# A change to a kernel

A Trainium2 kernel in Tile for eight cores. Each change is traced through the code before it is run; then its result is given, and at the end why.

## The inputs

From the reference program:

~~~python
kernel_name = 'mk_adaln_d1_jaxref_r4_1663d6'
~~~

The reference program's inputs, by name, type and shape, before any split over the cores:

~~~text
L0_attn_hidden_states: bfloat16 [2, 2048, 512]
L0_attn_in_proj_w: bfloat16 [2048, 512]
L0_attn_conv_w: bfloat16 [1024, 1, 4]
L0_attn_conv_b: bfloat16 [1024]
L0_attn_x_proj_w: bfloat16 [160, 1024]
L0_attn_dt_proj_w: bfloat16 [1024, 128]
L0_attn_dt_proj_b: bfloat16 [1024]
L0_attn_A_log: bfloat16 [1024, 16]
L0_attn_D: bfloat16 [1024]
L0_attn_out_proj_w: bfloat16 [512, 1024]
L0_ffn_factors: bfloat16 [8, 512, 512]
L0_ffn_bias: bfloat16 [512]
L0_c: bfloat16 [2, 512]
L0_wmod: bfloat16 [512, 3072]
~~~

## The kernel

This version passes the check below. Parts that the changes do not touch are left out, as marked.

~~~python
from contextlib import ExitStack
import numpy as np
import concourse.bass as bass
from concourse import mybir
BF = mybir.dt.bfloat16
F32 = mybir.dt.float32
AF = mybir.ActivationFunctionType
ALU = mybir.AluOpType
GROUPS = [list(range(8))]
W8 = ("core_a", "core_b", "hbm")
P = 128
NST = 16
EPS = 1e-5
BIG = 1e37
NCH = 4
TC = 512
H = 256
NG = NCH * NST
WARM = 5
def input_shard_spec():
    return {
        "L0_attn_hidden_states": ("core_a", None, None),
        "L0_attn_x_proj_w": (None, W8),
        "L0_attn_dt_proj_w": (W8, None),
        "L0_attn_dt_proj_b": (W8,),
        "L0_attn_A_log": (W8, None),
        "L0_attn_D": (W8,),
        "L0_attn_out_proj_w": (None, W8),
        "L0_ffn_factors": (None, W8, None),
        "L0_wmod": (None, W8),
    }
def kernel(tc, ins, outs):
    nc = tc.nc
    x = ins["L0_attn_hidden_states"]
    out = outs[0]
    table_np = np.zeros((8, 4), np.float32)
# ... lines 37 to 40 left out
    with ExitStack() as es:
        const = es.enter_context(tc.sbuf_pool(name="const", bufs=1))
        work = es.enter_context(tc.sbuf_pool(name="work", bufs=2))
# ... lines 44 to 52 left out
        def exchange(dst, src, **word):
            while open_colls:
                yield
            open_colls.append(1)
            ncoll[0] += 1
            with tc.collective(replica_groups=GROUPS, shared_outs=[dst], sems=1, stream=f"x{ncoll[0] % 4}") as cc:
                yield
                (recv,) = cc.sems
                inc = cc.remote_dma_broadcast_einops(dst, src, remote_sem=recv, **word)
                cc.wait_inc(recv, inc, acquire=[dst])
            open_colls.pop()
        def gather(dst, src, pat="R p f -> S p R f"):
            return exchange(dst, src, repeat=pat)
        def a2a(dst, src, pat="R p S f -> S p R f"):
            return exchange(dst, src, rearrange=pat)
        def run(g):
            for i, _ in enumerate(g):
                assert i < 200, g.__name__
        zero1 = const.tile([P, 1], F32, name="zero1")
        nc.vector.memset(zero1[:], 0.0)
        warm = const.tile([P, 1], F32, name="warm")
        nc.scalar.activation(warm[:], zero1[:], AF.Silu)
        ones = const.tile([P, P], F32, name="ones")
        nc.gpsimd.memset(ones[:], 1.0)
        ident = const.tile([P, P], BF, name="ident")
        nc.gpsimd.affine_select(out=ident[:], in_=ones[:], pattern=[[1, P]], base=0, channel_multiplier=-1,
                                compare_op=ALU.is_equal, fill=0.0)
        cmod = const.tile([8, P], BF, name="cmod")
        nc.scalar.dma_start(out=cmod[:], in_=ins["L0_c"][:, :].rearrange("b (k p) -> (b k) p", p=P))
        wmod = bcp.tile([P, 4, 384], BF, name="wmod", tag="Ct", bufs=3)
        nc.sync.dma_start(out=wmod[:], in_=ins["L0_wmod"][:, :].rearrange("(k p) n -> p k n", p=P))
        convb = const.tile([8, P], BF, name="convb")
        nc.scalar.dma_start(out=convb[:], in_=ins["L0_attn_conv_b"][:].rearrange("(k p) -> k p", p=P))
        convw = const.tile([P, 8, 4], BF, name="convw")
        nc.scalar.dma_start(out=convw[:], in_=ins["L0_attn_conv_w"][:, :, :].rearrange("(k p) o t -> p k (o t)", p=P))
        winh = work.tile([P, 8, 512], BF, name="winh", tag="WOF", bufs=1)
        w_in = ins["L0_attn_in_proj_w"]
        def load_wh(i, eng=nc.sync):
            eng.dma_start(out=winh[:, 2 * i:2 * i + 2, :],
                              in_=w_in[i * 256:(i + 1) * 256, :].rearrange("(e p) h -> p e h", p=P))
        load_wh(0)
        pid = nc.sync.partition_id()
        q = pid % 4
        win = work.tile([P, 512], BF, name="win", tag="ot", bufs=1)
        xr = [const.tile([P, 512], BF, name=f"xr{c}") for c in range(NCH)]
        def load_x(c):
            nc.sync.dma_start(out=xr[c][:], in_=x[0, bass.ds(q * P + c * TC, P), :])
        xh = const.tile([P, 512], BF, name="xh")
        nc.vector.memset(xh[:], 0.0)
        x4 = x[0].rearrange("(c t) h -> c t h", c=NCH)
        t0 = (q * P + 509) % 512
        load_x(0)
        nc.sync.dma_start(out=xh[0:3, :], in_=x4[0, bass.ds(t0, 3), :])
        nc.sync.dma_start(out=xh[3:12, :], in_=x4[bass.ds((q + 3) // 4, 3), bass.ds(t0, 3), :])
        tab = const.tile([P, 4], F32, name="tab")
        nc.sync.dma_start(out=tab[:], in_=table_dram[bass.ds(pid, 1), :].rearrange("a b -> (a b)").partition_broadcast(P))
        load_x(1)
        load_wh(1)
        load_wh(2)
        wxp0 = const.tile([P, P], BF, name="wxp0")
        nc.sync.dma_start(out=wxp0[:], in_=ins["L0_attn_x_proj_w"][0:P, :])
        wxp1 = const.tile([32, P], BF, name="wxp1")
        nc.sync.dma_start(out=wxp1[:], in_=ins["L0_attn_x_proj_w"][P:160, :])
        nc.sync.dma_start(out=win[:], in_=w_in[bass.ds(pid * P + 1024, P), :])
        dtw = const.tile([P, P], BF, name="dtw")
        nc.sync.dma_start(out=dtw[:], in_=ins["L0_attn_dt_proj_w"][:, :])
        dtb = const.tile([1, P], BF, name="dtb")
        nc.sync.dma_start(out=dtb[:], in_=ins["L0_attn_dt_proj_b"][:].rearrange("(o p) -> o p", o=1))
        alog = const.tile([P, NST], BF, name="alog")
        nc.sync.dma_start(out=alog[:], in_=ins["L0_attn_A_log"][:, :])
        dvec = const.tile([P, 1], BF, name="dvec")
        nc.sync.dma_start(out=dvec[:], in_=ins["L0_attn_D"][:].rearrange("(p o) -> p o", o=1))
        load_x(2)
        load_x(3)
        wout = const.tile([P, 4, P], BF, name="wout")
        nc.sync.dma_start(out=wout[:], in_=ins["L0_attn_out_proj_w"][:, :].rearrange("(k p) e -> p k e", p=P))
        biasr = const.tile([1, 512], BF, name="biasr")
        nc.sync.dma_start(out=biasr[:], in_=ins["L0_ffn_bias"][:].rearrange("(o e) -> o e", o=1))
        epst = const.tile([P, 1], F32, name="epst")
        nc.gpsimd.memset(epst[:], EPS)
        nhalf = const.tile([P, 1], F32, name="nhalf")
        nc.gpsimd.memset(nhalf[:], -0.5)
        onesb = const.tile([16, P], BF, name="onesb")
        S = [const.tile([P, 4, TC + 2], BF, name=f"S{g}") for g in range(2)]
        for g in range(2):
            nc.gpsimd.memset(S[g][:, :, 0:1], 0.0)
        carry = const.tile([P, NST, 2], BF, name="carry")
        nc.gpsimd.memset(carry[:], 0.0)
        nc.gpsimd.memset(onesb[:], 1.0)
        onesr = const.tile([1, TC], BF, name="onesr")
        nc.gpsimd.memset(onesr[:], 1.0)
        def ln_stats(src, rows, on_pool):
            if isinstance(src, list):
                st = small.tile([P, 2, 6], F32, name="st2", bufs=1)
                for i, s_ in enumerate(src):
                    nc.vector.bn_stats(st[:, i, :], s_)
            else:
                st = small.tile([P, 6], F32, name="st")
                nc.vector.bn_stats(st[:rows], src)
            mvt = small.tile([P, 2], F32, name="mvt")
            nc.vector.bn_aggr(mvt[:rows], st[:rows])
            rs = small.tile([P, 1], F32, name="rs")
            if on_pool:
                ve = small.tile([P, 1], F32, name="ve")
                nc.gpsimd.tensor_tensor(out=ve[:rows], in0=mvt[:rows, 1:2], in1=epst[:rows], op=ALU.add)
                nc.gpsimd.tensor_tensor(out=rs[:rows], in0=ve[:rows], in1=nhalf[:rows], op=ALU.pow)
            else:
                lv = small.tile([P, 1], F32, name="ve")
                nc.scalar.activation(lv[:rows], mvt[:rows, 1:2], AF.Ln, bias=epst[:rows])
                nc.scalar.activation(rs[:rows], lv[:rows], AF.Exp, scale=-0.5)
            return mvt, rs
        def normalize(src, rows, dst, st):
            nc.vector.tensor_scalar(out=dst, in0=src, scalar1=st[0][:rows, 0:1], scalar2=st[1][:rows],
                                    op0=ALU.subtract, op1=ALU.mult)
        WTh = [work.tile([P, 4, 512], BF, name=f"WT0{i}", tag=f"WT0{i}", bufs=1) for i in range(2)]
        WTg = work.tile([P, 8, 512], BF, name="WT1", tag="WT1", bufs=1)
        mods = const.tile([P, 6], F32, name="mods")
        modall = const.tile([P, 8, 6], F32, name="modall")
        gmod = gather(modall[:], mods[:])
        next(gmod)
        def transpose_w(src, pool_, tag):
            tp = pool_.tile([P, 512], BF, name="tpw", tag=tag)
            for k in range(4):
                nc.tensor.transpose(tp[:, k * P:(k + 1) * P], src[:, k * P:(k + 1) * P], ident[:])
            return tp
        def make_wt(e):
            pool_, tag = ((psb, "pb2"), (psb, "pb2"), (psb, "pb2"), (psb, "pb2"), (psy, "yp"), (psm, "mm"), (psb, "pb2"), (psb, "pb2"))[e]
            tp = transpose_w(winh[:, e, :], pool_, tag)
            if e == 0:
                nc.vector.tensor_copy(WTh[0][:, e, :], tp[:])
            else:
                nc.scalar.activation(WTh[e // 4][:, e % 4, :], tp[:], AF.Copy)
        def warm_pe(n):
            pw = psm.tile([P, 512], F32, name="pw", tag="mm")
            for _ in range(n):
                nc.tensor.matmul(pw[:], lhsT=ident[:], rhs=xr[0][:], start=True, stop=True)
        ctp = psm.tile([P, 8], BF, name="ctp", tag="mm")
        nc.tensor.transpose(ctp[:], cmod[:], ident[0:8, 0:8])
        csil = const.tile([P, 8], BF, name="csil")
        nc.scalar.activation(csil[:], ctp[:], AF.Silu)
        load_wh(3, nc.scalar)
        cbp = psm.tile([P, 8], BF, name="cbp", tag="mm")
        nc.tensor.transpose(cbp[:], convb[:], ident[0:8, 0:8])
        cbt = const.tile([P, 8], F32, name="cbt")
        nc.vector.tensor_copy(cbt[:], cbp[:])
        modp = psm.tile([P, 3, 2], F32, name="modp", tag="mm")
# ... lines 199 to 206 left out
        convwf = const.tile([P, 32], F32, name="convwf")
        nc.vector.tensor_copy(convwf[:], convw[:].rearrange("p k t -> p (k t)"))
        cdiag = work.tile([P, 32, P], BF, name="cdiag", tag="OR", bufs=1)
        def conv_diag(i):
            nc.gpsimd.affine_select(out=cdiag[:, i:i + 8, :], in_=convwf[:, i:i + 8].unsqueeze(2).to_broadcast([P, 8, P]),
                                    pattern=[[0, 8], [1, P]], base=0, channel_multiplier=-1,
                                    compare_op=ALU.is_equal, fill=0.0)
        xn0 = work.tile([P, 512], BF, name="xn0", bufs=1, tag="xn1")
        mv0 = const.tile([P, 2, 2], F32, name="mv0")
        sts0 = []
        for src in (xh, xr[0]):
            st = small.tile([P, 6], F32, name="st")
# ... lines 219 to 222 left out
        ve0 = const.tile([P, 2], F32, name="ve0")
        nc.gpsimd.tensor_tensor(out=ve0[:], in0=mv0[:, :, 1], in1=epst[:].to_broadcast([P, 2]), op=ALU.add)
        rs0 = const.tile([P, 2], F32, name="rs0")
# ... lines 226 to 231 left out
        st1 = small.tile([P, 6], F32, name="st")
        nc.vector.bn_stats(st1[:], xr[1][:])
        normalize(xr[0][:], P, xn0[:], (mv0[:, 1, :], rs0[:, 1:2]))
        normalize(xh[:], P, xh[:], (mv0[:, 0, :], rs0[:, 0:1]))
        tx = psm.tile([P, 4, P], BF, name="tx", tag="mm")
        for k in range(4):
            nc.tensor.transpose(tx[:, k, :], xn0[:, k * P:(k + 1) * P], ident[:])
        th = psm.tile([P, 4, 12], BF, name="th", tag="po", bufs=1)
        for k in range(4):
            nc.tensor.transpose(th[:, k, :], xh[0:12, k * P:(k + 1) * P], ident[0:12, 0:12])
        mv3 = modall[:].rearrange("p r (j b) -> p (r j) b", b=2)
        mtmp = const.tile([P, 24], F32, name="mtmp")
        nc.vector.tensor_scalar(out=mtmp[:], in0=mv3[:, :, 0], scalar1=tab[:, 0:1], scalar2=None, op0=ALU.mult)
        m = const.tile([P, 24], F32, name="m")
        nc.vector.scalar_tensor_tensor(out=m[:], in0=mv3[:, :, 1], scalar=tab[:, 1:2], in1=mtmp[:], op0=ALU.mult, op1=ALU.add)
        ca1 = const.tile([P, 4], F32, name="ca1")
        nc.vector.tensor_scalar(out=ca1[:], in0=m[:, 4:8], scalar1=1.0, scalar2=None, op0=ALU.add)
        sa, sb = m[:, 0:4], m[:, 12:16]
        w = P + 3
        hTs = {(c,): const.tile([P, 4, 1, w], BF, name=f"hT{c}") for c in range(NCH)}
        def modulate(eng_scalar, dst, src, k):
            if eng_scalar:
                nc.scalar.activation(dst, src, AF.Identity, scale=ca1[:, k:k + 1], bias=sa[:, k:k + 1])
            else:
                nc.vector.tensor_scalar(out=dst, in0=src, scalar1=ca1[:, k:k + 1], scalar2=sa[:, k:k + 1], op0=ALU.mult, op1=ALU.add)
        hal = const.tile([P, 4, 12], F32, name="hal")
        def halo(c):
            nc.vector.tensor_tensor(out=hTs[(c,)][:, :, 0, 0:3], in0=hal[:, :, 3 * c:3 * c + 3], in1=sa.unsqueeze(2).to_broadcast([P, 4, 3]), op=ALU.add)
# ... lines 260 to 263 left out
        halo(0)
        nc.vector.tensor_scalar(out=h0[:, :, 0, 0:3], in0=h0[:, :, 0, 0:3], scalar1=tab[:, 2:3], scalar2=None, op0=ALU.mult)
        make_wt(4)
        make_wt(5)
        XPT = const.tile([P, 8, 160], BF, name="XPT")
        xp_my = const.tile([P, 160], BF, name="xp_my")
        tpx = psm.tile([P, 160], BF, name="tpx", tag="po", bufs=1)
        nc.tensor.transpose(tpx[:, 0:P], wxp0[:], ident[:])
        nc.tensor.transpose(tpx[:, P:160], wxp1[:], ident[0:32, 0:32])
        nc.vector.tensor_copy(xp_my[:], tpx[:])
        make_wt(6)
        make_wt(7)
        mv1 = small.tile([P, 2], F32, name="mvt")
        nc.vector.bn_aggr(mv1[:], st1[:])
        UA, GA, DL, BC = [None] * NCH, [None] * NCH, [None] * NCH, [None] * NCH
        def deint(ap):
            return ap.rearrange("p t (j two) -> p t two j", two=2)
        def par_out(ap):
            return ap.rearrange("p t (two j) -> p t two j", two=2)
        def inproj(chs, e, ):
            nt = len(chs)
            pp = psm.tile([P, nt, w], F32, name="ph", tag="mm")
            for k in range(4):
                nc.tensor.matmul(pp[:], lhsT=WTh[e // 4][:, e % 4, k * P:(k + 1) * P], rhs=hTs[chs][:, k, :, :], start=(k == 0), stop=(k == 3))
            return pp
        def evac_h(chs, e, pp, dve):
            hp = work.tile([P, len(chs), w], BF, name=f"hp{len(chs)}", bufs=3)
            if dve:
                nc.vector.tensor_copy(hp[:], pp[:])
            else:
                nc.scalar.activation(hp[:], pp[:], AF.Copy)
            return hp
        def conv(chs, e, hp, pool_, tag):
            pc = pool_.tile([P, len(chs), P], F32, name="pc", tag=tag)
            for t in range(4):
                nc.tensor.matmul(pc[:], lhsT=cdiag[:, e * 4 + t, :], rhs=hp[:, :, t:t + P], start=(t == 0), stop=(t == 3))
            return pc
        def evac_u(u, e, pc, silu):
            nc.scalar.activation(par_out(u[:, e]), deint(pc[:]), AF.Silu if silu else AF.Identity, bias=cbt[:, e:e + 1])
        def send_tile(nt, name):
            return work.tile([P, 8, nt, P], BF, name=name, tag=f"ugs{nt}", bufs=3 - nt)
        def recv_tile(nt, name):
            return const.tile([P, 8, nt, P], BF, name=name)
        step = [-1]
        po_held = [0]
        def short(shape, dt_, name):
            po_free = 0 <= step[0] < 38
            return psm.tile(shape, dt_, name=name, tag="po" if po_free else "mm", bufs=1 if po_free else 3)
        def fl(t):
            return t[:].rearrange("p r t f -> p r (t f)")
        def xproj(chs, u):
            nt = len(chs)
            dl = work.tile([P, nt * P], BF, name="dl", bufs=1)
            bc = work.tile([32, nt * P], BF, name="bc", bufs=1)
            pd = psm.tile([P, nt, P], F32, name="pd", tag="mm")
            for e in range(8):
                nc.tensor.matmul(pd[:], lhsT=XPT[:, e, 0:P], rhs=u[:, e], start=(e == 0), stop=(e == 7))
            pb = psm.tile([32, nt, P], F32, name="pb", tag="mm")
            for e in range(8):
                nc.tensor.matmul(pb[:], lhsT=XPT[:, e, P:160], rhs=u[:, e], start=(e == 0), stop=(e == 7))
            yield
            nc.scalar.activation(dl[:], pd[:].rearrange("p t f -> p (t f)"), AF.Copy)
            nc.scalar.activation(bc[:], pb[:].rearrange("p t f -> p (t f)"), AF.Copy)
            yield dl, bc
        def send_dl_bc(chs, dl, bc, apart=0):
            nt = len(chs)
            DLt = recv_tile(nt, f"DL{chs[0]}")
            yield from gather(fl(DLt), dl[:])
            for t, c in enumerate(chs):
                DL[c] = DLt[:, :, t, :]
            for _ in range(apart):
                yield
            BCd = nc.dram_tensor(f"BC{chs[0]}", [32, nt * 2, 8, 64], BF)
            yield from gather(BCd[:, :, :, :], bc[:].rearrange("p (t j) -> p t j", j=64), "R p t j -> S p t R j")
            for t, c in enumerate(chs):
                BC[c] = BCd[:, 2 * t:2 * t + 2, :, :].rearrange("n t r j -> n t (r j)")
        def send_u(chs, u):
            Ut = recv_tile(len(chs), f"U{chs[0]}")
            yield from a2a(fl(Ut), fl(u))
            for t, c in enumerate(chs):
                UA[c] = Ut[:, :, t, :]
        def send_g(chs, gt):
            Gt = recv_tile(len(chs), f"G{chs[0]}")
            yield from a2a(fl(Gt), fl(gt))
            for t, c in enumerate(chs):
                GA[c] = Gt[:, :, t, :]
        def front_now(chs, u, px, side):
# ... lines 351 to 353 left out
            for e in range(11):
                if e < 8:
                    hp = evac_h(chs, e, pps.pop(e), True)
                    if e < 6:
                        pps[e + 2] = inproj(chs, e + 2)
# ... lines 359 to 361 left out
                if 1 <= e < 9:
                    evac_u(u, e - 1, pcs.pop(e - 1), True)
                if e >= 3 and px is not None:
                    i = e - 3
                    nc.tensor.matmul(px[:, 0, 0:P], lhsT=XPT[:, i, 0:P], rhs=u[:, i], start=(i == 0), stop=(i == 7))
        c0, c1 = (0,), (1,)
        sts, xns = {}, {}
        gX = gather(XPT[:], xp_my[:])
        run(gX)
        def ln_late(c, e):
            if e == 0:
                sts[c] = ln_stats(xr[c][:], P, True)
            else:
                xns[c] = work.tile([P, 512], BF, name=f"xn{c}", tag=f"xn{c % 2}", bufs=1)
                normalize(xr[c][:], P, xns[c][:], sts[c])
        txs = {}
        def turn(c):
            txs[c] = psm.tile([P, 4, P], BF, name="tx", tag="mm")
            for k in range(4):
                nc.tensor.transpose(txs[c][:, k, :], xns[c][:, k * P:(k + 1) * P], ident[:])
        def side0(e):
            if e == 0:
                rs1 = small.tile([P, 1], F32, name="rs")
                ve1 = small.tile([P, 1], F32, name="ve")
# ... lines 386 to 399 left out
        px = psy.tile([P, 2, TC], F32, name="px", tag="yp")
        front_now(c0, u0, px, side0)
        dl0 = work.tile([P, P], BF, name="dl", bufs=1)
        bc0 = work.tile([32, P], BF, name="bc", bufs=1)
        nc.scalar.activation(dl0[:], px[:, 0, 0:P], AF.Copy)
        for i in range(8):
            nc.tensor.matmul(px[0:32, 1, 0:P], lhsT=XPT[:, i, P:160], rhs=u0[:, i], start=(i == 0), stop=(i == 7))
# ... lines 407 to 409 left out
        aneg = const.tile([P, NST], F32, name="aneg")
        tp = psm.tile([P, P], BF, name="tpd", tag="mm")
        nc.tensor.transpose(tp[:], dtw[:], ident[:])
        dtwt = const.tile([P, P], BF, name="dtwt")
        nc.vector.tensor_copy(dtwt[:], tp[:])
        dvf = const.tile([P, 1], F32, name="dvf")
        ddiag = const.tile([P, P], BF, name="ddiag")
        cb1 = m[:, 16:20]
        gvs = {}
        def constants():
            nc.gpsimd.tensor_copy(dvf[:], dvec[:])
            nc.gpsimd.tensor_tensor(out=ddiag[:], in0=ident[:], in1=dvf[:].to_broadcast([P, P]), op=ALU.mult)
            nc.vector.tensor_scalar(out=m[:, 16:20], in0=m[:, 16:20], scalar1=1.0, scalar2=None, op0=ALU.add)
            yield
            sg, ab = {}, {}
            gs = (("ga", m[:, 8:12]), ("gb", m[:, 20:24]))
            for nm, g_ in gs:
                sg[nm] = const.tile([P, 4], F32, name=nm + "s")
                nc.vector.tensor_scalar(out=sg[nm][:], in0=g_, scalar1=0.0, scalar2=2.0, op0=ALU.is_ge, op1=ALU.mult)
                ab[nm] = const.tile([P, 4], F32, name=nm + "a")
                nc.vector.scalar_tensor_tensor(out=ab[nm][:], in0=g_, scalar=-1.0, in1=g_, op0=ALU.mult, op1=ALU.max)
            yield
            for nm, _ in gs:
                nc.vector.tensor_scalar(out=ab[nm][:], in0=ab[nm][:], scalar1=0.25, scalar2=None, op0=ALU.max)
            yield
            for nm, _ in gs:
                gvs[nm] = const.tile([P, 4], F32, name=nm + "v")
                nc.vector.scalar_tensor_tensor(out=gvs[nm][:], in0=sg[nm][:], scalar=-1.0, in1=ab[nm][:], op0=ALU.add, op1=ALU.mult)
            yield
        def pview(ap):
            return ap.rearrange("p r (t j) -> p t r j", t=2)
        chunk = [dict() for _ in range(NCH)]
        def prep(c):
            d = chunk[c]
            while DL[c] is None:
                yield
            DLv = pview(DL[c])
            dt = work.tile([P, 2, TC], F32, name="dt")
            e1 = work.tile([P, 2, TC], F32, name="e1", bufs=1)
            def v_():
                pd = short([P, TC], F32, "pdt")
                nc.tensor.matmul(pd[:], lhsT=dtb[:], rhs=onesr[:], start=True, stop=False)
                nc.tensor.matmul(pd[:], lhsT=dtwt[:], rhs=DLv[:, v_.par], start=False, stop=True)
                return pd
            def plus(par, v):
                nc.vector.scalar_tensor_tensor(out=dt[:, par, :], in0=v[:], scalar=0.0, in1=e1[:, par, :], op0=ALU.max, op1=ALU.add)
            def cut():
                if c > 0:
                    dcol = small.tile([P, 2], F32, name="dcol", bufs=2)
                    nc.vector.tensor_copy(dcol[:, 0:1], dt[:, 0, H:H + 1])
                    nc.vector.tensor_copy(dcol[:, 1:2], dts[:, H:H + 1])
                    ab = small.tile([P, 2, NST], BF, name="abx", bufs=2)
                    for i in range(2):
                        nc.scalar.activation(ab[:, i, :], aneg[:], AF.Exp, scale=dcol[:, i:i + 1])
                    d["ab"] = ab
                nc.vector.memset(dt[:, 0, H:H + 1], BIG)
                nc.vector.memset(dts[:, H:H + 1], BIG)
            if c == 0:
# ... lines 468 to 472 left out
                dtu = work.tile([P, 2, TC], BF, name="dtu")
                dts = work.tile([P, TC], F32, name="dts")
                U = pview(UA[c])
                for par in range(2):
                    e1p = e1[:, par, :]
                    nc.scalar.activation(e1p, e1p, AF.Exp, scale=-1.0)
                    nc.scalar.activation(e1p, e1p, AF.Ln, bias=1.0)
                    plus(par, vs[par])
# ... lines 481 to 486 left out
                return
            if True:
                v_.par = 0
                v = v_()
# ... lines 491 to 498 left out
                yield
                nc.scalar.activation(e1[:], e1[:], AF.Exp, scale=-1.0)
                v_.par = 0
                v = v_()
# ... lines 503 to 515 left out
            dts = work.tile([P, TC], F32, name="dts")
            nc.vector.tensor_tensor(out=dts[:], in0=dt[:, 0, :], in1=dt[:, 1, :], op=ALU.add)
            while UA[c] is None:
                yield
            U = pview(UA[c])
            dtu = work.tile([P, 2, TC], BF, name="dtu")
# ... lines 522 to 525 left out
        def send_wg():
            tp = psm.tile([P, 512], BF, name="tpw", tag="po", bufs=1)
            for k in range(4):
                nc.tensor.transpose(tp[:, k * P:(k + 1) * P], win[:, k * P:(k + 1) * P], ident[:])
            wt_my = work.tile([P, 512], BF, name="wt_my", tag="xn2", bufs=1)
            nc.vector.tensor_copy(wt_my[:], tp[:])
            run(gather(WTg[:], wt_my[:]))
        gconst = constants()
        def side1(e):
            if e in (1, 2):
                ln_late(e + 1, 1)
            if 3 <= e < 7:
                next(gconst)
            if e == 6:
                next(pg0)
            if e == 7:
                send_wg()
                halo(2)
                halo(3)
        u1 = send_tile(1, "u1")
        pg0 = prep(0)
        front_now(c1, u1, None, side1)
        nc.scalar.preload_act_table_set("natural_log_exp_and_others")
        nc.scalar.activation(aneg[:], alog[:], AF.Exp)
# ... lines 550 to 553 left out
        def prep_q0(c):
            d = chunk[c]
            bs = small.tile([16, TC], BF, name="bs", bufs=1)
            nc.sync.dma_start(out=bs[:], in_=BC[c][0:16, 0, :])
            cs = small.tile([16, TC], BF, name="cs", bufs=1)
            nc.sync.dma_start(out=cs[:], in_=BC[c][16:32, 0, :])
            yield
            yield
            d["c0"] = small.tile([16, 1], BF, name="c0", bufs=2)
            nc.gpsimd.tensor_copy(d["c0"][:], cs[:, H:H + 1])
            bcm = small.tile([16, TC], BF, name="bcm", bufs=1)
# ... lines 565 to 567 left out
            while po_held[0]:
                yield
            pq = short([P, TC], F32, "pq")
            nc.tensor.matmul(pq[:], lhsT=onesb[:], rhs=bcm[:], start=True, stop=True)
            q0 = work.tile([P, TC], BF, name="q0")
            nc.scalar.activation(q0[:], pq[:], AF.Copy)
            yield
            nc.gpsimd.tensor_tensor(out=q0[:], in0=q0[:], in1=d["dtu"][:, 0, :], op=ALU.mult)
            d["q0"] = q0
            yield
        def seam(c):
            d = chunk[c]
            vv = small.tile([P, NST], BF, name="vv", bufs=1)
            nc.gpsimd.tensor_tensor(out=vv[:], in0=d["ab"][:, 0, :], in1=carry[:, :, 1], op=ALU.mult)
            yield
            yield
            tv = psm.tile([NST, P], BF, name="tv", tag="mm")
            nc.tensor.transpose(tv[:], vv[:], ident[:])
            d["vT"] = small.tile([NST, P], BF, name="vT", bufs=1)
            yield
            nc.scalar.activation(d["vT"][:], tv[:], AF.Copy)
            yield
        def silu_run(*tiles):
            for t_ in tiles:
                f = t_[:].rearrange("p e t f -> p (e t f)")
                nc.scalar.activation(f, f, AF.Silu)
            nc.scalar.preload_act_table_set("natural_log_exp_and_others")
        raw = [()]
        wts = {}
        def front(chs):
            nt = len(chs)
            hT = hTs[chs]
            prev = None
            for k in range(5):
                cur = None
                if k < 4:
                    cur = psm.tile([P, nt, P], BF, name="tph", tag="mm")
                    for t, c in enumerate(chs):
                        nc.tensor.transpose(cur[:, t, :], xns[c][:, k * P:(k + 1) * P], ident[:])
                if k > 0:
                    modulate(1, hT[:, k - 1, :, 3:w], prev[:], k - 1)
                prev = cur
                yield
            u = send_tile(nt, f"u{chs[0]}")
# ... lines 612 to 632 left out
            yield
            yield from send_dl_bc(chs, dl, bc)
            yield from send_u(chs, u)
        def send1():
            dl, bc = next(xg1)
            yield
            yield from send_dl_bc(c1, dl, bc, 2)
            yield
            yield
            yield from send_u(c1, u1)
        def gates(chs):
            gt = send_tile(2, f"g{chs[0]}")
            prev = None
            for e in range(9):
                if e > 0:
                    nc.scalar.activation(par_out(gt[:, e - 1]), deint(prev[:]), AF.Copy)
                if e == 8:
                    break
                pp = prev = psm.tile([P, 2, P], F32, name="pg", tag="mm")
                for t, c in enumerate(chs):
                    for k in range(4):
                        nc.tensor.matmul(pp[:, t, :], lhsT=WTg[:, e, k * P:(k + 1) * P], rhs=hTs[(c,)][:, k, 0, 3:w], start=(k == 0), stop=(k == 3))
                yield
            wts.setdefault("gates", []).append(1)
            if len(wts["gates"]) == 2:
                wts["gates_done"] = 1
            raw[0] = (gt,)
            while raw[0]:
                yield
            yield from send_g(chs, gt)
        def out_prep():
            def po_free():
                while po_held[0]:
                    yield
            fac = work.tile([P, 4, 512], BF, name="fac", bufs=1)
            for i in range(2):
                nc.sync.dma_start(out=fac[64 * i:64 * i + 64], in_=ins["L0_ffn_factors"][4 * i:4 * i + 4, :, :].rearrange("r p e -> p r e"))
            id2 = const.tile([P, 64], BF, name="id2")
            nc.gpsimd.tensor_tensor(out=id2[:], in0=ident[:, 0:64], in1=ident[:, 64:P], op=ALU.add)
            WOF = work.tile([P, 12, 512], BF, name="WOF", tag="WOF", bufs=1)
            WO, WF = WOF[:, 0:8], WOF[:, 8:12]
            wts.update(WO=WO, WF=WF)
            dg = work.tile([P, 4, P], F32, name="dg", bufs=1)
            for k in range(4):
                nc.vector.tensor_scalar(out=dg[:, k, :], in0=ident[:], scalar1=gvs["gb"][:, k:k + 1], scalar2=None, op0=ALU.mult)
            for _ in range(7):
                yield
            yield from po_free()
            pf = short([64, 512], F32, "pf")
            for r in range(4):
                nc.tensor.matmul(pf[:], lhsT=id2[:], rhs=fac[:, r, :], start=(r == 0), stop=(r == 3))
            wf_my = work.tile([64, 512], BF, name="wf_my", tag="xn0", bufs=1)
            nc.scalar.activation(wf_my[:], pf[:], AF.Copy, scale=float(8 ** -0.5))
            yield
            WFd = nc.dram_tensor("WFd", [8, 64, 512], BF)
            yield from gather(WFd[:, :, :], wf_my[:], "R p f -> S R p f")
            yield from po_free()
            rp = short([P, 512], F32, "rp")
            for k in range(4):
                nc.tensor.matmul(rp[:, k * P:(k + 1) * P], lhsT=ones[:], rhs=dg[:, k, :], start=True, stop=True)
            brow = work.tile([P, 512], BF, name="gbrow", bufs=1)
            nc.scalar.activation(brow[:], rp[:], AF.Copy)
            yield
            while "gates_done" not in wts:
                yield
            WR = work.tile([P, 8, 512], BF, name="WR", tag="WT1", bufs=1)
            yield from gather(WR[:], wout[:].rearrange("p k e -> p (k e)"))
            nc.sync.dma_start(out=WF, in_=WFd[:, :, :].rearrange("(k t) p e -> (t p) k e", t=2))
            dga = const.tile([P, 4, P], BF, name="dga")
            for k in range(4):
                nc.vector.tensor_scalar(out=dga[:, k, :], in0=ident[:], scalar1=gvs["ga"][:, k:k + 1], scalar2=None, op0=ALU.mult)
            for _ in range(4):
                yield
            prev = None
            for e in range(9):
                cur = None
                if e < 8:
                    cur = psm.tile([P, 512], F32, name="two", tag="mm")
                    for k in range(4):
                        nc.tensor.matmul(cur[:, k * P:(k + 1) * P], lhsT=WR[:, e, k * P:(k + 1) * P], rhs=dga[:, k, :], start=True, stop=True)
                if e:
                    nc.scalar.activation(WO[:, e - 1, :], prev[:], AF.Copy)
                prev = cur
                yield
            wts["ready"] = 1
            br = const.tile([1, 512], BF, name="br")
            nc.gpsimd.tensor_tensor(out=br[:], in0=biasr[:], in1=brow[0:1, :], op=ALU.mult)
            for k in range(4):
                nc.gpsimd.tensor_tensor(out=WF[:, k, :], in0=WF[:, k, :], in1=brow[:], op=ALU.mult)
                yield
            wts.update(br=br)
        def send_y(c):
            YR = work.tile([P, 8, P], BF, name="YR")
            yield from a2a(YR[:], chunk[c]["ys"][:])
            for _ in range(0 if c == NCH - 1 else 2):
                yield
            chunk[c]["YR"] = YR
        late = []
        def out_phase(c):
            while "YR" not in chunk[c] or "ready" not in wts:
                yield
            YR = chunk[c]["YR"]
            last = c == NCH - 1
            if last:
                pos = [psm.tile([P, H], F32, name=f"po{i}", tag=t_, bufs=n_) for i, (t_, n_) in enumerate((("po", 1), ("mm", 3)))]
            else:
                po = psm.tile([P, 512], F32, name="po", tag="mm" if c == 1 else "po", bufs=3 if c == 1 else 1)
                pos = [po[:, 0:H], po[:, H:TC]]
            if not last:
                nc.tensor.matmul(po[:], lhsT=ident[:], rhs=xr[c][:], start=True, stop=False)
                for e in range(8):
                    nc.tensor.matmul(po[:], lhsT=YR[:, e, :], rhs=wts["WO"][:, e, :], start=False, stop=(e == 7))
            else:
                for i in range(2):
                    nc.tensor.matmul(pos[i][:], lhsT=ident[:], rhs=xr[c][:, i * H:(i + 1) * H], start=True, stop=False)
                for i in range(2):
                    for e in range(8):
                        nc.tensor.matmul(pos[i][:], lhsT=YR[:, e, :], rhs=wts["WO"][:, e, i * H:(i + 1) * H], start=False, stop=(e == 7))
            if last:
                warm_pe(6)
            yield
            yield
            mvt, rs = ln_stats([p_[:] for p_ in pos] if last else po[:], P, not last)
            if not last:
                nm = small.tile([P, 1], F32, name="nm")
                nc.gpsimd.tensor_tensor(out=nm[:], in0=mvt[:, 0:1], in1=rs[:], op=ALU.mult)
                nc.gpsimd.tensor_tensor(out=nm[:], in0=zero1[:], in1=nm[:], op=ALU.subtract)
            yield
            yield
            xn2 = [work.tile([P, H], BF, name=f"xn2{i}", bufs=1) for i in range(2)]
            for i in range(2):
                if last:
                    normalize(pos[i][:], P, xn2[i][:], (mvt, rs))
                else:
                    nc.scalar.activation(xn2[i][:], po[:, i * H:(i + 1) * H], AF.Identity, scale=rs[:], bias=nm[:])
            yield
            yield
            h2 = [work.tile([P, 2, P], BF, name=f"h2{i}", bufs=1) for i in range(2)]
            for i in range(2):
                tp = psm.tile([P, 2, P], BF, name="tp2", tag="mm")
                for k in range(2):
                    nc.tensor.transpose(tp[:, k, :], xn2[i][:, k * P:(k + 1) * P], ident[:])
                for k in range(2):
                    c1_, s1_ = cb1[:, 2 * i + k:2 * i + k + 1], sb[:, 2 * i + k:2 * i + k + 1]
                    if last and i:
                        nc.vector.tensor_scalar(out=h2[i][:, k, :], in0=tp[:, k, :], scalar1=c1_, scalar2=s1_, op0=ALU.mult, op1=ALU.add)
                    else:
                        nc.scalar.activation(h2[i][:, k, :], tp[:, k, :], AF.Identity, scale=c1_, bias=s1_)
            yield
            if not last:
                OR = work.tile([P, 8, 512], BF, name="OR", tag=("OR", "WT1", "OR")[c], bufs=1)
            def store(cols, eng=nc.sync):
                for b in range(2):
                    eng.dma_start(out=out[b, c * TC:(c + 1) * TC, cols].rearrange("(q p) h -> p q h", p=P), in_=OR[:, 4 * b:4 * b + 4, cols])
            def ffn(cols):
                nc.tensor.matmul(po[:, cols], lhsT=onesb[0:1, :], rhs=wts["br"][:, cols], start=False, stop=False, skip_group_check=True)
                for k in range(4):
                    nc.tensor.matmul(po[:, cols], lhsT=h2[k // 2][:, k % 2, :], rhs=wts["WF"][:, k, cols], start=False, stop=(k == 3), skip_group_check=True)
            while "br" not in wts:
                yield
            if not last:
                cols = slice(0, 512)
                ffn(cols)
                yield
                ot = work.tile([P, 512], BF, name="ot", bufs=1)
                nc.scalar.activation(ot[:], po[:], AF.Copy)
                yield from gather(OR[:], ot[:])
                yield
                if c == NCH - 2:
                    late.append(lambda: store(cols, nc.scalar))
                else:
                    store(cols)
                return
            ots = []
            for i in range(2):
                cols = slice(i * H, (i + 1) * H)
                nc.tensor.matmul(pos[i][:], lhsT=onesb[0:1, :], rhs=wts["br"][:, cols], start=False, stop=False, skip_group_check=True)
                for k in range(4):
                    nc.tensor.matmul(pos[i][:], lhsT=h2[k // 2][:, k % 2, :], rhs=wts["WF"][:, k, cols], start=False, stop=(k == 3), skip_group_check=True)
                ots.append(work.tile([P, H], BF, name="oth", bufs=2))
                if i:
                    nc.vector.tensor_copy(ots[i][:], pos[i][:])
                else:
                    nc.scalar.activation(ots[i][:], pos[i][:], AF.Copy)
            ORs = [work.tile([P, 8, H], BF, name=f"OR{i}", tag=f"WT0{i}", bufs=1) for i in range(2)]
            for i in range(2):
                run(gather(ORs[i][:], ots[i][:]))
            for i in range(2):
                for b in range(2):
                    nc.sync.dma_start(out=out[b, c * TC:(c + 1) * TC, i * H:(i + 1) * H].rearrange("(q p) h -> p q h", p=P),
                                      in_=ORs[i][:, 4 * b:4 * b + 4, :])
            yield
        Bts, Cts, As, Bs, Zs, yps, cbs = {}, {}, {}, {}, {}, {}, {}
        def load_b(k):
            if 2 * k < NG:
                c, n = divmod(2 * k, NST)
                Bts[k] = bcp.tile([P, 2, 2, TC], BF, name="Bt", tag="Bt")
                nc.sync.dma_start(out=Bts[k][:], in_=BC[c][n:n + 2].partition_broadcast(P))
        def load_c(k):
            if 2 * k < NG:
                c, n = divmod(2 * k, NST)
                Cts[k] = bcp.tile([P, 2, 2, TC], BF, name="Ct", tag="Ct", bufs=3)
                nc.sync.dma_start(out=Cts[k][:], in_=BC[c][16 + n:18 + n].partition_broadcast(P))
        def exps(g):
            if g >= NG:
                return
            c, n = divmod(g, NST)
            d = chunk[c]
            assert "dt" in d, (g, [t[1].__name__ for t in tasks])
            a01 = scp.tile([P, 2, TC], BF, name="a01", bufs=6)
            for t in ([slice(0, 1), slice(1, 2)] if g == 0 else [slice(0, 2)]):
                nc.scalar.activation(a01[:, t], d["dt"][:, t], AF.Exp, scale=aneg[:, n:n + 1])
            a2 = scp.tile([P, TC], F32, name="a2", bufs=5)
            nc.scalar.activation(a2[:], d["dts"][:], AF.Exp, scale=aneg[:, n:n + 1])
            As[g] = (a01, a2)
        def input_b(g):
            if g >= NG:
                return
            c, n = divmod(g, NST)
            b = scp.tile([P, 2, TC], BF, name="b")
            nc.vector.tensor_tensor(out=b[:], in0=chunk[c]["dtu"][:], in1=Bts[g // 2][:, g % 2], op=ALU.mult)
            Bs[g] = b
        def input_p(g):
            if g >= NG:
                return
            b = Bs[g]
            pr = scp.tile([P, TC], BF, name="pr", bufs=2)
            nc.vector.tensor_tensor(out=pr[:], in0=As[g][0][:, 1, :], in1=b[:, 0, :], op=ALU.mult)
            pb2 = psb.tile([P, TC], F32, name="pb2")
            nc.tensor.matmul(pb2[:], lhsT=ident[:], rhs=b[:, 1, :], start=True, stop=False)
            if g >= NST:
                nc.tensor.matmul(pb2[:, H:H + 1], lhsT=ident[:], rhs=cbs[g // 4][:, g % 4:g % 4 + 1], start=False, stop=False, skip_group_check=True)
            nc.tensor.matmul(pb2[:], lhsT=ident[:], rhs=pr[:], start=False, stop=True)
            Bs[g] = pb2
        def scan(g):
            c, n = divmod(g, NST)
            s = S[n // 4 % 2]
            a2 = As[g][1]
            pb2 = Bs.pop(g)
            nc.vector.tensor_tensor_scan(out=s[:, n % 4, 1:TC + 1], data0=a2[:], data1=pb2[:],
                                         initial=s[:, n % 4, 0:1], op0=ALU.mult, op1=ALU.add)
        def outputs(g):
# ... lines 875 to 877 left out
            z = scp.tile([P, 2, TC], BF, name="z", bufs=4)
# ... lines 879 to 882 left out
            w_ = scp.tile([P, TC], BF, name="w")
# ... lines 884 to 891 left out
            if g % 4 == 0 and NST <= g + 4 < NG:
                k = (g + 4) // 4
                n4 = 4 * k % NST
                cbs[k] = small.tile([P, 4], BF, name="cb", bufs=3)
                nc.gpsimd.tensor_tensor(out=cbs[k][:], in0=chunk[4 * k // NST]["ab"][:, 1, n4:n4 + 4], in1=carry[:, n4:n4 + 4, 1], op=ALU.mult)
            Zs[g] = z
        def accumulate(g):
# ... lines 899 to 902 left out
            if n == 0:
                yps[c] = psy.tile([P, 2, TC], F32, name="yp")
                for par in range(2):
                    nc.tensor.matmul(yps[c][:, par, :], lhsT=ddiag[:], rhs=d["U"][:, par], start=True, stop=False)
                nc.tensor.matmul(yps[c][:, 0, :], lhsT=ident[:], rhs=d["q0"][:], start=False, stop=False)
            if n == 8 and c > 0:
                nc.tensor.matmul(yps[c][:, 0, H:H + 1], lhsT=d["vT"][:], rhs=d["c0"][:], start=False, stop=False, skip_group_check=True)
            z = Zs.pop(g)
            for par in (1, 0):
                nc.tensor.matmul(yps[c][:, par, :], lhsT=ident[:], rhs=z[:, par, :], start=False, stop=(n == NST - 1))
        def finish_y(c):
            ys = work.tile([P, 8, P], BF, name="ys", bufs=1)
            ysv = ys[:].rearrange("p r (j t) -> p t r j", t=2)
            ypv = yps[c][:].rearrange("p t (r j) -> p t r j", j=64)
            if c < NCH - 1:
                nc.vector.tensor_tensor(out=ysv, in0=ypv, in1=pview(GA[c]), op=ALU.mult)
            else:
                for par in (1, 0):
                    nc.vector.tensor_tensor(out=ysv[:, par], in0=ypv[:, par], in1=pview(GA[c])[:, par], op=ALU.mult)
            chunk[c]["ys"] = ys
        LAG = 3
        tasks = []
        TASKS = [
# ... lines 926 to 1004 left out
~~~

## The check

Each version is built for the chip and then run in the instruction-level simulator with its race detector on. The run must end, and the outputs must be finite and agree with the reference within bounds. A version can fail by a data race, a semaphore race, a deadlock, NaN or inf, wrong values, a read of memory that it has not written, or a refusal by the build. The simulator fills memory that was never written with NaN and refuses most reads of bytes that still belong to an earlier tile. Tile gives a tile its slot at its first write; tiles of one tag take their slots in the order in which the code first writes them, while other ready work may be reordered; a deadlock over slots is found when the kernel is built. The race detector takes semaphore waits and drains, with what follows from them, as order. Queue order serves between TensorE's matmuls and transposes, except in the row-tile case below; on another engine it does not order a compute instruction's write after an earlier compute instruction's read, whatever the distance. It also counts as data races, when nothing orders them, two engines on one PSUM bank and 32-partition quadrant, reads included; two matmuls from different row tiles of one tiling mode into one bank and quadrant; and two Pool instructions in which different Q7 cores both read or both write the same 16 partitions, the cores being counted from each operand's start partition. A wait on an engine's compute instruction covers its earlier compute instructions. Most reads of SBUF or PSUM bytes last written under another tensor's name are refused, padding included.

## Change 1, to the kernel above

~~~diff
--- before.py
+++ after.py
@@ -126,8 +126,8 @@
         load_x(3)
         wout = const.tile([P, 4, P], BF, name="wout")
         nc.sync.dma_start(out=wout[:], in_=ins["L0_attn_out_proj_w"][:, :].rearrange("(k p) e -> p k e", p=P))
-        biasr = const.tile([1, 512], BF, name="biasr")
-        nc.sync.dma_start(out=biasr[:], in_=ins["L0_ffn_bias"][:].rearrange("(o e) -> o e", o=1))
+        biasr = const.tile([4, P], BF, name="biasr")
+        nc.sync.dma_start(out=biasr[:], in_=ins["L0_ffn_bias"][:].rearrange("(k p) -> k p", p=P))
         epst = const.tile([P, 1], F32, name="epst")
         nc.gpsimd.memset(epst[:], EPS)
         nhalf = const.tile([P, 1], F32, name="nhalf")
@@ -672,53 +672,60 @@
             WOF = work.tile([P, 12, 512], BF, name="WOF", tag="WOF", bufs=1)
             WO, WF = WOF[:, 0:8], WOF[:, 8:12]
             wts.update(WO=WO, WF=WF)
-            dg = work.tile([P, 4, P], F32, name="dg", bufs=1)
+            dgs = {}
+            for nm in ("ga", "gb"):
+                dgs[nm] = const.tile([P, 4, P], BF, name=nm + "dg")
+            def diag(nm):
+                for k in range(4):
+                    nc.vector.tensor_scalar(out=dgs[nm][:, k, :], in0=ident[:], scalar1=gvs[nm][:, k:k + 1], scalar2=None, op0=ALU.mult)
+            diag("gb")
+            for _ in range(7):
+                yield
+            yield from po_free()
+            pf = short([P, 4, 64], F32, "pf")
             for k in range(4):
-                nc.vector.tensor_scalar(out=dg[:, k, :], in0=ident[:], scalar1=gvs["gb"][:, k:k + 1], scalar2=None, op0=ALU.mult)
-            for _ in range(7):
-                yield
+                for r in range(4):
+                    nc.tensor.matmul(pf[:, k, :], lhsT=fac[:, r, k * P:(k + 1) * P], rhs=id2[:], start=(r == 0), stop=(r == 3))
+            wf_my = work.tile([P, 512], BF, name="wf_my", tag="xn0", bufs=1)
+            nc.scalar.activation(wf_my[:, 0:256], pf[:].rearrange("p k i -> p (k i)"), AF.Copy, scale=float(8 ** -0.5))
+            yield
+            WFR = work.tile([P, 8, 256], BF, name="WFR", tag="fac", bufs=1)
+            yield from gather(WFR[:], wf_my[:, 0:256])
             yield from po_free()
-            pf = short([64, 512], F32, "pf")
-            for r in range(4):
-                nc.tensor.matmul(pf[:], lhsT=id2[:], rhs=fac[:, r, :], start=(r == 0), stop=(r == 3))
-            wf_my = work.tile([64, 512], BF, name="wf_my", tag="xn0", bufs=1)
-            nc.scalar.activation(wf_my[:], pf[:], AF.Copy, scale=float(8 ** -0.5))
-            yield
-            WFd = nc.dram_tensor("WFd", [8, 64, 512], BF)
-            yield from gather(WFd[:, :, :], wf_my[:], "R p f -> S R p f")
-            yield from po_free()
-            rp = short([P, 512], F32, "rp")
-            for k in range(4):
-                nc.tensor.matmul(rp[:, k * P:(k + 1) * P], lhsT=ones[:], rhs=dg[:, k, :], start=True, stop=True)
-            brow = work.tile([P, 512], BF, name="gbrow", bufs=1)
-            nc.scalar.activation(brow[:], rp[:], AF.Copy)
+            tb = short([P, 4], BF, "tb")
+            nc.tensor.transpose(tb[:], biasr[:], ident[0:4, 0:4])
+            biasc = const.tile([P, 4], BF, name="biasc")
+            nc.scalar.activation(biasc[:], tb[:], AF.Copy)
             yield
             while "gates_done" not in wts:
                 yield
             WR = work.tile([P, 8, 512], BF, name="WR", tag="WT1", bufs=1)
             yield from gather(WR[:], wout[:].rearrange("p k e -> p (k e)"))
-            nc.sync.dma_start(out=WF, in_=WFd[:, :, :].rearrange("(k t) p e -> (t p) k e", t=2))
-            dga = const.tile([P, 4, P], BF, name="dga")
-            for k in range(4):
-                nc.vector.tensor_scalar(out=dga[:, k, :], in0=ident[:], scalar1=gvs["ga"][:, k:k + 1], scalar2=None, op0=ALU.mult)
+            diag("ga")
             for _ in range(4):
                 yield
+            br = const.tile([1, 512], BF, name="br")
             prev = None
-            for e in range(9):
+            for e in range(14):
                 cur = None
-                if e < 8:
+                if e < 13:
                     cur = psm.tile([P, 512], F32, name="two", tag="mm")
                     for k in range(4):
-                        nc.tensor.matmul(cur[:, k * P:(k + 1) * P], lhsT=WR[:, e, k * P:(k + 1) * P], rhs=dga[:, k, :], start=True, stop=True)
-                if e:
-                    nc.scalar.activation(WO[:, e - 1, :], prev[:], AF.Copy)
+                        if e < 8:
+                            lhsT = WR[:, e, k * P:(k + 1) * P]
+                        elif e < 12:
+                            lhsT = WFR[:, 2 * (e - 8):2 * (e - 8) + 2, k * 64:(k + 1) * 64]
+                        else:
+                            lhsT = biasc[:, k:k + 1]
+                        nc.tensor.matmul(cur[0:1 if e == 12 else P, k * P:(k + 1) * P], lhsT=lhsT,
+                                         rhs=dgs["ga" if e < 8 else "gb"][:, k, :], start=True, stop=True)
+                if 0 < e < 13:
+                    nc.scalar.activation(WOF[:, e - 1, :], prev[:], AF.Copy)
+                elif e == 13:
+                    nc.scalar.activation(br[:], prev[0:1, :], AF.Copy)
                 prev = cur
-                yield
-            wts["ready"] = 1
-            br = const.tile([1, 512], BF, name="br")
-            nc.gpsimd.tensor_tensor(out=br[:], in0=biasr[:], in1=brow[0:1, :], op=ALU.mult)
-            for k in range(4):
-                nc.gpsimd.tensor_tensor(out=WF[:, k, :], in0=WF[:, k, :], in1=brow[:], op=ALU.mult)
+                if e == 8:
+                    wts["ready"] = 1
                 yield
             wts.update(br=br)
         def send_y(c):
~~~

### Trace

1. The diff, hunk by hunk.
- `biasr` goes from [1, 512] to [4, P] BF in `const`; its DMA view becomes `"(k p) -> k p"`.
- `dg` (F32, `work`) gives way to two BF const tiles, `gadg` and `gbdg`, filled by `diag(nm)` on VectorE.
- `pf` becomes [P, 4, 64] F32 through `short`, with the operands swapped: `fac` stationary, `id2` moving.
- `wf_my` becomes [P, 512] under tag `xn0`, with only columns 0:256 written and sent.
- The DRAM tensor `WFd` and its later load into `WF` go. `WFR` [P, 8, 256] under tag `fac` is the new gather destination.
- `rp` and `brow` go; `tb` [P, 4] BF in PSUM and `biasc` [P, 4] come.
- `dga` gives way to `diag("ga")`.
- The `two` loop grows from 9 to 14 trips, writing all of `WOF` and then `br`. The Pool multiplies go, and `ready` is set inside the loop.

2. `biasr`. Row k, column p holds bias[128k+p]. The only other reader was the removed Pool multiply. `nc.tensor.transpose(tb[:], biasr[:], ident[0:4, 0:4])` has K=4 and gives `tb[p,k]` = bias[128k+p]. The PSUM output is BF, like the input, and each row has 4 elements, an even dense run. The Trainium skill's PSUM page says a transpose of 2-byte elements writes pairs as whole words; two aligned pairs lose nothing. ScalarE reads BF from PSUM into `biasc`, and all 128x4 elements are written.

3. `diag`. `gvs["gb"]` is written in `constants()` before `out_prep` used it for the old `dg`, and the read stays at the same place in the code. `dgs["gb"][p,k,j]` is gb[128k+p] for j=p, else 0. `diag("ga")` sits where the `dga` loop was. Could the two tiles share a slot, being assigned to a dict entry? They have different names, `gadg` and `gbdg`, and no other printed tile uses either. The same form, `sg[nm] = const.tile(..., name=nm + "s")`, keeps two tiles live together in the passing code, so names separate them.

4. `pf`. For k=0, r=0..3: lhsT `fac[:, r, 0:128]` is [128, 128] and rhs `id2` is [128, 64], so out[e,i] is the sum over p with p mod 64 = i of fac[p,r,e]. Partitions 0..63 carry factors 0..3 and 64..127 carry 4..7, so four accumulations add all eight factors. Trip k=3 ends at column 511. The tile takes 4*64*4 = 1024 bytes, inside one bank. Does the start at k=1 damage k=0? That start clears written-bits of the bank and not data, and group k=0 ended at r=3, so nothing accumulates onto it again. The groups run one after another, which is the safe case.

5. `wf_my`. ScalarE writes 0:256 from a [P, 4, 64] view flattened to 256, with scale 8^-0.5. The gather reads exactly `wf_my[:, 0:256]`. Columns 256:512 are unwritten, but nothing reads them. Tag `xn0` has the 1024-byte row of the earlier [P, 512] BF tiles.

6. `WFR` and tag `fac`. `fac` takes 4*512*2 = 4096 bytes; `WFR` takes 8*256*2 = 4096. With `bufs=1`, `WFR` needs `fac` released. The readers of `fac` are the 16 `pf` matmuls, all issued before the gather. Is there a cycle? The send needs `wf_my`, which needs `pf`, which needs `fac`; none of these needs `WFR`.
Could a fast peer write `WFR` while this core still reads `fac`? The destination is declared in `shared_outs=[dst]`, and Tile collectives carry ready signals for which peers wait. `WR` on tag `WT1` and the `OR` tiles reuse slots in that way. The local reads then follow `cc.wait_inc(recv, inc, acquire=[dst])`.

7. The gather's default pattern puts source R's [P, 256] at `WFR[p, R, :]`, so `WFR[e, R, 64k+i]` is row 64R+i, column 128k+e. The number of exchanges in `out_prep` stays at two, so the stream rotation by `ncoll[0] % 4` is unchanged. `open_colls` still admits one at a time.

8. The loop by hand.
- e=0: `cur` from `WR[:, 0]` with `gadg`; no evacuation.
- e=1: `WOF[:, 0]` from the tile of e=0.
- e=8: lhsT `WFR[:, 0:2, 64k:64k+64]`, [128, 2, 64], 128 stationary columns; column 64t+i is global row 64t+i. `WOF[:, 7]` is written, then `ready` is set. All eight slices of `WO` are thus issued before `out_phase` may read them.
- e=9: `WOF[:, 8]`, which is `WF[:, 0]`. The old load put row 128k+64t+p at partition 64t+p of `WF[:, k]`, the same place.
- e=11: `WFR[:, 6:8]`, the last pair in bounds. e=12: `WOF[:, 11]`, the last of twelve slices.
- e=12 also computes `cur[0:1, 128k:128k+128]` from `biasc[:, k:k+1]`, giving bias times gb.
- e=13: no new tile; `br` from `prev[0:1, :]`, all 512 columns written by four matmuls. Then `wts.update(br=br)`.

9. Legality. The [128, 2, 64] stationary operand steps one row in dim 0; its later dims step 256 and 1 elements inside the partition: offset at most 7*256+255 = 2047 of a 2048-element row. The skill's SBUF page takes partitions from dim 0 and makes every later dim an element step along the partition, which this obeys. No printed matmul uses a two-free-dim lhsT, though moving operands with several dims are common. The Trainium skill does not forbid it. M=1 at e=12 starts at partition 0; matmul outputs are F32 and inputs BF throughout.

10. `ready` versus `br`. `out_phase` now starts at most one yield earlier and reads `WF` only behind `while "br" not in wts`. That flag is set after `WOF[:, 11]` and `br` are issued. It comes 14 yields after the loop starts, against 13 before; its effect on the left-out task schedule is not visible, but the guard itself still holds.

11. Slots of tag `mm` (3). Could five more `two` tiles meet a pinned tile and deadlock? Each `two` tile is read by one ScalarE copy on the next trip, and that copy needs no later `mm` tile. `out_phase(0)` pins `po`, not `mm`; `out_phase(1)` pins one `mm` slot until `ffn`, leaving two that always drain. `ffn` needs `br`, whose tile was issued earlier. No cycle closes in the printed lines. Tag `po` is taken by `pf` and `tb` where `pf` and `rp` took it, with the same `po_free` waits.

12. Races. `WOF` is written by ScalarE only, where a DMA and Pool wrote it before; its readers are TensorE matmuls ordered by Tile. The evacuation at trip e reads `prev`'s bank while `cur` is in another slot, hence another bank. Space falls: `dg` (2048 bytes), `gbrow` and `dga` go, while two 1024-byte tiles and a small `biasc` come.

13. Weighing. Numerically, gb is rounded to BF as `brow` was, the diagonal products are taken in F32 and rounded once; no zero meets an unwritten value. The riskiest access is the remote write into `WFR` over `fac`, closed by `shared_outs=[dst]` with the `wait_inc` acquire. What remains open is the builder's acceptance of the three-dim stationary operand, which nothing printed refuses. The forecast is a pass.

Verdict before the run: it passes the check (chance of passing: 80 in 100).

### Result

The version was refused by the build.

~~~text
AssertionError: matmul: the stationary operand (lhsT) lowers to [[2048, 128], [256, 2], [1, 64]], which must be a [K, M] pattern with exactly one free dimension (got 3 dims including the partition dim); slice or rearrange lhsT so its free dims merge (the compiler back end: "RHS AP can only have one free dimension")
~~~

## Why change 1 failed

Another version passed the same check. Against the failing version:

~~~diff
--- before.py
+++ after.py
@@ -710,15 +710,17 @@
                 cur = None
                 if e < 13:
                     cur = psm.tile([P, 512], F32, name="two", tag="mm")
+                    rhs = dgs["ga" if e < 8 else "gb"]
                     for k in range(4):
+                        cols = slice(k * P, (k + 1) * P)
                         if e < 8:
-                            lhsT = WR[:, e, k * P:(k + 1) * P]
+                            nc.tensor.matmul(cur[:, cols], lhsT=WR[:, e, cols], rhs=rhs[:, k, :], start=True, stop=True)
                         elif e < 12:
-                            lhsT = WFR[:, 2 * (e - 8):2 * (e - 8) + 2, k * 64:(k + 1) * 64]
+                            for t in range(2):
+                                nc.tensor.matmul(cur[64 * t:64 * t + 64, cols], lhsT=WFR[:, 2 * (e - 8) + t, k * 64:(k + 1) * 64],
+                                                 rhs=rhs[:, k, :], start=True, stop=True)
                         else:
-                            lhsT = biasc[:, k:k + 1]
-                        nc.tensor.matmul(cur[0:1 if e == 12 else P, k * P:(k + 1) * P], lhsT=lhsT,
-                                         rhs=dgs["ga" if e < 8 else "gb"][:, k, :], start=True, stop=True)
+                            nc.tensor.matmul(cur[0:1, cols], lhsT=biasc[:, k:k + 1], rhs=rhs[:, k, :], start=True, stop=True)
                 if 0 < e < 13:
                     nc.scalar.activation(WOF[:, e - 1, :], prev[:], AF.Copy)
                 elif e == 13:
~~~

The fault is the stationary operand at trips e=8 to 11: `lhsT = WFR[:, 2 * (e - 8):2 * (e - 8) + 2, k * 64:(k + 1) * 64]`. `WFR` is [P, 8, 256], so a partition row holds 2048 elements. The slice keeps 2 blocks with step 256 and 64 elements with step 1. The inner run covers 64 elements and the next block starts 256 elements after this one starts, so the two free dims cannot merge. The pattern is the message's `[[2048, 128], [256, 2], [1, 64]]`.

The deciding rule comes from the message: lhsT must be a [K, M] pattern with exactly one free dimension. The Trainium skill's SBUF page lets a general operand carry several later dims. The first such matmul, e=8 with k=0, is likely the one refused; the message names no trip.

The repair's loop `for t in range(2)` takes `WFR[:, 2 * (e - 8) + t, k * 64:(k + 1) * 64]`, one run of 64, and writes `cur[64 * t:64 * t + 64, cols]`. Row 64t+i holds the value that column 64t+i of the refused operand would have given, so this is a cure with the same arithmetic. The first and last branches only restate the other matmuls.

On a chip. The build refuses this version, so no program exists and nothing reaches a chip.

The trace in hindsight. Step 9 went wrong. It wrote down the exact pattern, later dims stepping "256 and 1 elements inside the partition", observed that "No printed matmul uses a two-free-dim lhsT", and then closed with "The Trainium skill does not forbid it". It assumed that what holds for moving operands such as `rhs=DLv[:, v_.par]`, whose free dims do not merge either, holds for weights. Every other printed lhsT, `XPT[:, e, 0:P]`, `cdiag[:, e * 4 + t, :]`, `WTh[e // 4][:, e % 4, k * P:(k + 1) * P]` among them, has one free run, and 64 against a step of 256 shows that this one does not collapse. Step 13 kept the doubt but ranked the remote write into `WFR` as the riskiest access.

Step 12 is loose: before the change ScalarE already wrote the `WO` part of `WOF`; only `WF` came from the DMA and Pool. The yield counts of step 10 recount correctly. The trace named no second fault.

To carry over. When a change puts a slice of a gathered tile on the stationary side of a matmul, write out its [step, count] pairs and check that the free dims merge into one: block step equal to inner count times inner step. A multi-dim moving operand that passes is no evidence for lhsT.
